# A change to a kernel

A Trainium2 kernel in raw Bass. Each change is traced through the code before it is run; then its result is given, and at the end why.

## The inputs

The reference program's inputs, by name, type and shape:

~~~text
x: float32 [6250, 512]
src: int32 [106250]
dst: int32 [106250]
L0_gnn_W: float32 [512, 512]
L0_gnn_b: float32 [512]
L0_gnn_gamma: float32 [512]
L0_gnn_beta: float32 [512]
L0_ffn_gate_w: float32 [16, 512]
L0_ffn_re_w1: float32 [16, 512, 256]
L0_ffn_re_b1: float32 [16, 256]
L0_ffn_re_w2: float32 [16, 256, 512]
L0_ffn_re_b2: float32 [16, 512]
L0_ffn_se_w1: float32 [2, 512, 256]
L0_ffn_se_b1: float32 [2, 256]
L0_ffn_se_w2: float32 [2, 256, 512]
L0_ffn_se_b2: float32 [2, 512]
~~~

## The kernel

This version passes the check below. Parts that the changes do not touch are left out, as marked.

~~~python
from contextlib import ExitStack
import concourse.bass as bass
from concourse import mybir
F32 = mybir.dt.float32
F16 = mybir.dt.float16
I32 = mybir.dt.int32
ALU = mybir.AluOpType
ACT = mybir.ActivationFunctionType
AX = mybir.AxisListType
P = 128
N = 6250
D = 512
KD = D // P
T = -(-N // P)
NP = T * P
# ... lines 16 to 18 left out
RING = 16
PACK = 2
LAG_PACKS = 3
LAG = (LAG_PACKS + 1) * PACK
CPART, CBLK = 128, 7
# ... lines 24 to 28 left out
YS = 1024.0
EPS = 1e-5
HID = 256
KH = HID // P
EXPERTS = 16
SHARED = 2
NE = EXPERTS + SHARED
TOP = 4
# ... lines 37 to 54 stand in the diff
        def ps(name, shape, dt):
            return ctx.enter_context(nc.psum_tensor(name, shape, dt))
        def sem(name):
            return ctx.enter_context(nc.semaphore(name))
        big = sb("big", [P, T * D], F32)
        x_all = big[:, :].rearrange("p (t d) -> p t d", d=D)
# ... lines 61 to 70 left out
        arena = sb("arena", [P, RING * 2 * D], F16)
# ... lines 72 to 93 left out
        ident = sb("ident", [P, P], F32)
        upper16 = sb("upper16", [P, P], F16)
        ones16 = sb("ones16", [P, P], F16)
        ident16 = sb("ident16", [P, P], F16)
# ... lines 98 to 115 left out
        sel_flat = sel[:, :, :].rearrange("p k n -> p (k n)")
# ... lines 117 to 127 left out
        wex_f = sb("wex_f", [P, 8], F32)
        wex_s = sb("wex_s", [P, 8], I32)
        scl = wex_s[:, :].bitcast(F32)
        scale_w1, scale_w2, scale_h, unscale_1, unscale_2 = (scl[:, i:i + 1] for i in range(5))
        b1c = sb("b1c", [P, NE * KH], F32)
# ... lines 133 to 135 left out
        gate = sb("gate", [P, KD, EXPERTS], F32)
# ... lines 137 to 140 left out
        ve2 = sb("ve2", [P, 2], F32)
        r2 = sb("r2", [P, 2], F32)
# ... lines 143 to 151 stand in the diff
            for shape, dt in specs:
                size = 1
                for q in shape:
                    size *= q
                width = size if dt == F16 else 2 * size
                v = base[:, at:at + width]
                if dt != F16:
                    v = v.bitcast(dt)
                if len(shape) > 1:
                    names = "abcd"[:len(shape)]
                    v = v.rearrange("p (" + " ".join(names) + ") -> p " + " ".join(names), **dict(zip(names, shape)))
                out_views.append(v)
# ... lines 164 to 188 stand in the diff
        s_wused = sem("s_wused")
        s_wlo = sem("s_wlo")
# ... lines 191 to 205 left out
        s_x1 = sem("s_x1")
# ... lines 207 to 209 left out
        s_xn = sem("s_xn")
# ... lines 211 to 219 left out
        s_bc = sem("s_bc")
# ... lines 221 to 229 left out
        s_tok = sem("s_tok")
        s_b2 = sem("s_b2")
# ... lines 232 to 238 stand in the diff
        s_l1 = sem("s_l1")
        s_g = sem("s_g")
        s_hlo = sem("s_hlo")
        s_l2 = sem("s_l2")
        s_y = sem("s_y")
        s_bst0 = sem("s_bst0")
        s_bst1 = sem("s_bst1")
        s_btab = sem("s_btab")
# ... lines 247 to 254 left out
        s_wraw, s_wst, s_xr, s_x1st, s_xnst = [s_wraw0, s_wraw1], [s_wst0, s_wst1], [s_xr0, s_xr1], [s_x1st0, s_x1st1], [s_xnst0, s_xnst1]
        s_wl, s_bst, s_yk, s_fl, s_ost = [s_wl0, s_wl1], [s_bst0, s_bst1], [s_yk0, s_yk1], [s_fl0, s_fl1], [s_ost0, s_ost1]
# ... lines 257 to 261 left out
        s_fd = sem("s_fd")
# ... lines 263 to 301 left out
        s_go = sem("s_go")
        block = ctx.enter_context(nc.Block())
        @block.sync
        def _(sp):
# ... lines 306 to 322 left out
            sp.sem_inc(s_ytab, 1)
            sp.dma_start(b1c[:, :], b1_cols).then_inc(s_b1, 16)
            sp.dma_start(gate[:, :, :], gate_t.rearrange("(k p) e -> p k e", p=P)).then_inc(s_gate, 16)
            def load_raw(e, j):
                sp.dma_start(wraw[:, j, 0, :].rearrange("p (k n) -> p k n", k=KD), w1[bass.ds(e, 1)].rearrange("e (k p) n -> p (e k) n", p=P)).then_inc(s_wraw[j], 16)
                sp.dma_start(wraw[:, j, 1, :].rearrange("p (k n) -> p k n", k=KH), w2[bass.ds(e, 1)].rearrange("e (k p) n -> p (e k) n", p=P)).then_inc(s_wraw[j], 16)
# ... lines 329 to 334 left out
            for j in range(2):
                sp.wait_ge(s_wused, NE + j - 1)
                load_raw(j, j)
            with sp.Fori(0, NE // 2 - 1) as i:
# ... lines 339 to 342 left out
            for j in range(2):
                sp.wait_ge(s_wlo, NE - 1 + j)
# ... lines 345 to 355 stand in the diff
                for j in range(2):
                    sp.wait_ge(s_u, 2 * h + j - 1)
                    sp.dma_start(xr[:, j, :], xt(x, 2 * h + j)).then_inc(s_xr[j], 16)
                    store_rows(2 * h + j - 2, j)
            sp.wait_ge(s_u, T - 2)
            sp.dma_start(xr[:, 0, :], xt(x, T - 1)).then_inc(s_xr[0], 16)
            for t in range(T - 3, T):
                store_rows(t, t % 2)
            for j in range(2):
                sp.wait_ge(s_x1st[j], 16 * ((T + 1 - j) // 2))
                sp.wait_ge(s_xnst[j], 16 * ((T + 1 - j) // 2))
# ... lines 367 to 398 stand in the diff
        def _(pool):
            n = [0]
            def link(ins):
                n[0] += 1
                ins.then_inc(s_pool, 1)
                pool.wait_ge(s_pool, n[0])
            pool.iota(iota_rep[:, :, :], [[1, P], [0, OH]], base=0, channel_multiplier=0,
                      allow_small_or_imprecise_dtypes=True).then_inc(s_const, 1)
            pool.iota(iota16[:, :], [[1, P]], base=0, channel_multiplier=0,
                      allow_small_or_imprecise_dtypes=True).then_inc(s_const, 1)
            pool.iota(iota_t[:, :], [[1, T]], base=0, channel_multiplier=0,
                      allow_small_or_imprecise_dtypes=True).then_inc(s_const, 1)
            pool.iota(tbase[:, :], [[P, T]], base=0, channel_multiplier=0,
                      allow_small_or_imprecise_dtypes=True).then_inc(s_const, 1)
            pool.iota(chunk_id[:, :], [[CPART, CBLK]], base=0, channel_multiplier=1,
                      allow_small_or_imprecise_dtypes=True).then_inc(s_const, 1)
# ... lines 415 to 419 left out
            pool.affine_select(out=ident[:, :], in_=ones[:, :], pattern=[[-1, P]], compare_op=ALU.is_equal,
                               fill=0.0, base=0, channel_multiplier=1).then_inc(s_const, 1)
# ... lines 422 to 434 left out
            pool.sem_inc(s_landed, CPAD)
            def gathers(g, first):
                for q in range(RING // PACK):
                    pool.wait_ge(s_sel, CPAD + g * RING + (q + 1) * PACK)
                    pool.sem_inc(s_go, 1)
                    for k in range(q * PACK, (q + 1) * PACK):
                        pool.indirect_dma_start(rows[:, k, :], None, ytab, bass.IndirectOffsetOnAxis(ap=idx[:, k:k + 1], axis=0)).then_inc(s_gather[q], 16)
                    if q >= LAG_PACKS or not first:
                        pool.wait_ge(s_gather[(q - LAG_PACKS) % (RING // PACK)], (g + 1 if q >= LAG_PACKS else g) * 16 * PACK)
                        pool.sem_inc(s_landed, PACK)
            gathers(0, True)
            with pool.Fori(1, groups) as g:
                gathers(g, False)
            for q in range(RING // PACK - LAG_PACKS, RING // PACK):
                pool.wait_ge(s_gather[q], groups * 16 * PACK)
# ... lines 450 to 503 stand in the diff
                    pool.sem_inc(s_go, 1)
                pool.tensor_copy(idx4[:, j, :], slot_i[:, bass.ds(t, 1), :].rearrange("p a k -> p (a k)")).then_inc(s_i4, 1)
                pool.wait_ge(s_i4, t + 1)
                pool.sem_inc(s_go, 1)
                for k in range(TOP):
                    pool.indirect_dma_start(yk[:, j, k, :], None, btab, bass.IndirectOffsetOnAxis(ap=idx4[:, j, k:k + 1], axis=0)).then_inc(s_yk[j], 16)
# ... lines 510 to 516 left out
        def _(dve):
            n = [0]
            def link(ins):
                n[0] += 1
                ins.then_inc(s_cdve, 1)
                dve.wait_ge(s_cdve, n[0])
# ... lines 523 to 682 left out
            link(nc.vector.tensor_tensor(bn_b[:, :], hmv[:, :, 0], bn_a[:, :], ALU.mult))
            link(nc.vector.tensor_tensor(bn_b[:, :], bcol[:, 2, :], bn_b[:, :], ALU.subtract))
            link(nc.vector.tensor_scalar(c1[:, :], rstd[:, :], 1.0, None, ALU.add))
            link(nc.vector.scalar_tensor_tensor(c2[:, :], mv[:, :, 0], -1.0, rstd[:, :], ALU.mult, ALU.mult))
            dve.sem_inc(s_bn, 1)
            dve.sem_inc(s_hmv, 1)
            def residual(t, j, steady):
# ... lines 690 to 696 stand in the diff
                nc.vector.tensor_tensor(x1[:, j, :], bank[j][:, :], x1[:, j, :], ALU.add).then_inc(s_x1, 1)
                dve.wait_ge(s_x1, t + 1)
                nc.vector.bn_stats(st2[:, j, :], x1[:, j, :]).then_inc(s_st2, 1)
                dve.wait_ge(s_st2, t + 1)
                dve.sem_inc(s_go, 1)
                nc.vector.bn_aggr(mv2[:, j, :], st2[:, j, :]).then_inc(s_mv2, 1)
                dve.wait_ge(s_mv2, t + 1)
                nc.vector.tensor_scalar(ve2[:, j:j + 1], mv2[:, j, 1:2], EPS, None, ALU.add).then_inc(s_ve2, 1)
# ... lines 705 to 729 stand in the diff
            full = [P, T, EXPERTS]
            over = lambda a: a.unsqueeze(2).to_broadcast(full)
            dve.wait_ge(s_lgc, T)
            dve.wait_ge(s_bc, 5)
            link(V.tensor_reduce(vec_a[:, 0, :], logits, AX.X, ALU.max))
            V.tensor_tensor(probs, logits, over(vec_a[:, 0, :]), ALU.subtract).then_inc(s_sub, 1)
# ... lines 736 to 749 left out
            V.tensor_tensor(vec_a, top_v, top_v[:, 0:1, :].to_broadcast([P, TOP, T]), ALU.subtract).then_inc(s_topv, 1)
            dve.wait_ge(s_rank, 1)
            HG = T * EXPERTS // 2
# ... lines 753 to 769 left out
            while step < EXPERTS:
                link(V.tensor_copy(b_e[:, 0:step], a_e[:, 0:step]))
                link(V.tensor_tensor(b_e[:, step:], a_e[:, step:], a_e[:, 0:EXPERTS - step], ALU.add))
# ... lines 773 to 783 stand in the diff
            for k in range(TOP):
                link(V.tensor_tensor(tmp_a, hot[:, k], rank_s, ALU.mult))
                link(V.tensor_reduce(r_f[:, :, k], tmp_a, AX.X, ALU.add))
            link(V.tensor_copy(slot_i, r_f))
            ti = tmp_b.rearrange("p t e -> p (t e)")[:, 0:T * TOP].bitcast(I32).rearrange("p (t k) -> p t k", k=TOP)
# ... lines 789 to 798 left out
            def places(t, wait):
                for k in range(TOP):
                    j = k % 2
                    if wait or k >= 2:
                        dve.wait_ge(s_inv, t * TOP + k - 1)
                    nc.vector.tensor_scalar(oh_r[:, j, :], iota16[:, :], r_f[:, bass.ds(t, 1), k:k + 1].rearrange("p a k -> p (a k)"), None, ALU.is_equal)
                    bcol_tk = b_f[:, bass.ds(t, 1), k:k + 1].rearrange("p a k -> p (a k)")
                    nc.vector.tensor_scalar(oh_b[:, j, 0, :], iota_b, bcol_tk, pcol[:, 0:1], ALU.is_equal, ALU.mult)
                    nc.vector.tensor_scalar(oh_b[:, j, 1, :], iota_b, bcol_tk, iota_t[:, bass.ds(t, 1)], ALU.is_equal, ALU.mult).then_inc(s_ohr, 1)
            places(0, False)
# ... lines 809 to 828 stand in the diff
                    if m == 0 and wait:
                        dve.wait_ge(s_l2, b)
                    nc.vector.tensor_scalar(hh[:, m, :], g_s[:, m, :], scale_h, None, ALU.mult).then_inc(s_hhi, 1)
# ... lines 832 to 872 stand in the diff
            def rows_hi(g, k):
                t = g * GRP + k
                nc.scalar.activation(z[:, k, :], x_all[:, bass.ds(t, 1), :].rearrange("p a d -> p (a d)"), ACT.Identity, bias=ybi[:, bass.ds(t, 1)],
                                     scale=ysc[:, bass.ds(t, 1)]).then_inc(s_z, 1)
                act.wait_ge(s_z, t + 1)
                nc.scalar.activation(yrow[:, k, 0:D], z[:, k, :], ACT.Copy).then_inc(s_yhi, 1)
# ... lines 879 to 889 left out
            def finish_tile(t, par, more=True):
# ... lines 891 to 893 left out
                nc.scalar.activation(agg_s[:, :], agg_b[par][:, :], ACT.Copy, scale=dinv_ys[:, bass.ds(t, 1)]).then_inc(s_aggs, 1)
                act.wait_ge(s_at, t + 2)
                nc.scalar.activation(agg_ts[:, :, :], at_ps[:, :, :], ACT.Copy).then_inc(s_ats, 1)
# ... lines 897 to 907 left out
            def gelu_tile(t, j, steady):
                if steady:
                    act.wait_ge(s_t1, t - 1)
                for m in range(KD):
                    last = nc.scalar.activation(g_tile[:, j, m, :], h_t[:, m, bass.ds(t * P, P)], ACT.Gelu, bias=bn_b[:, m:m + 1], scale=bn_a[:, m:m + 1])
                last.then_inc(s_gelu, 1)
            def norm_row(t, j, steady):
# ... lines 915 to 922 stand in the diff
                    act.wait_ge(s_lg, t - 1)
                nc.scalar.activation(x_ts[:, j], cut(2 + j, KD), ACT.Copy).then_inc(s_xT, 1)
# ... lines 925 to 944 left out
            act.wait_ge(s_sub, 1)
# ... lines 946 to 972 stand in the diff
            nc.tensor.matmul(deg_ps[:, 0:T], ones[0:1, 0:P], ones[0:1, 0:T], start=True, stop=False)
            with pe.Fori(0, NB // 2) as i:
                for k in range(2):
                    pe.wait_ge(s_oh, 4 * i + 2 * k + 2)
                    for c in range(OH):
                        mm = nc.tensor.matmul(deg_ps[:, 0:T], oh_l[:, k, :, c], oh_h[:, k, :, c], start=False, stop=False)
                    mm.then_inc(s_ohused, 1)
            nc.tensor.matmul(deg_ps[:, 0:T], zero16[:, 0:P], zero16[:, 0:T], start=False, stop=True).then_inc(s_deg, 1)
            pe.wait_ge(s_rng, 1)
            for a in range(2):
                mm = nc.tensor.transpose(rt_ps[0:T, a * CPART:(a + 1) * CPART], rng[:, a, :], ident[0:CPART, 0:CPART])
            mm.then_inc(s_rt, 1)
# ... lines 985 to 992 left out
            pe.sem_inc(s_agg, 1)
            pe.sem_inc(s_consumed, RING + CPAD)
# ... lines 995 to 1012 left out
            def turn(t):
                pe.wait_ge(s_aggs, t + 3)
                for k in range(KD):
                    mm = nc.tensor.transpose(at_ps[:, k, :], agg_s[:, k * P:(k + 1) * P], ident[:, :])
                mm.then_inc(s_at, 1)
# ... lines 1018 to 1056 left out
            def gate_logits(t, j, steady):
# ... lines 1058 to 1060 left out
                for m in range(KD):
                    mm = nc.tensor.matmul(bank[4 + j][:, 0:EXPERTS], x_ts[:, j, m, :], gate[:, m, :], start=(m == 0), stop=(m == KD - 1))
# ... lines 1063 to 1085 left out
            HG = T * EXPERTS // 2
            for h in range(2):
                nc.tensor.matmul(bank[h][:, 0:HG], upper16[:, :], mflat[:, h * HG:(h + 1) * HG], start=True, stop=True)
                mm = nc.tensor.matmul(bank[2 + h][:, 0:HG], ones16[:, :], mflat[:, h * HG:(h + 1) * HG], start=True, stop=True)
            mm.then_inc(s_rank, 1)
            nc.tensor.matmul(bank[4][:, 0:2 * RB], zero16[:, 0:P], zero16[:, 0:2 * RB], start=True, stop=False)
            with pe.Fori(0, T) as t:
                for k in range(TOP):
# ... lines 1094 to 1118 stand in the diff
                    for q in range(2):
# ... lines 1120 to 1137 stand in the diff
    from concourse.bass_utils import run_bass_kernel_spmd
    nc = bacc.Bacc("TRN2", target_bir_lowering=False, num_devices=1)
    edges = CPAD * P - EDGES
    dst_rows = np.pad(np.asarray(dst), (0, edges), constant_values=NP).reshape(CPAD, P)
    src_rows = np.pad(np.asarray(src), (0, edges)).reshape(CPAD, P)
    laid = {
        "x": np.pad(np.asarray(x), ((0, NP - N), (0, 0))),
# ... lines 1145 to 1164 left out
~~~

## The check

Each version is built for the chip and then run in the instruction-level simulator with its race detector on. The run must end, and the outputs must be finite and agree with the reference within bounds. A version can fail by a data race, a semaphore race, a deadlock, NaN or inf, wrong values, a read of memory that it has not written, or a refusal by the build. The simulator fills memory that was never written with NaN and refuses most reads of bytes that still belong to an earlier tile.

## Change 1, to the kernel above

~~~diff
--- before.py
+++ after.py
@@ -37,18 +37,18 @@
 SB = 2 * P
 ROUTED_SB = (NP * TOP + EXPERTS * SB) // SB
 SHARED_SB = -(-NP // SB)
-NSB = ROUTED_SB + SHARED * SHARED_SB
 RB = 2 * ROUTED_SB
+UNITS = SHARED * KH
 WL = KD * HID
 MAX_FROM, SPLIT_FROM = 2, 29
-assert NSB % 2 == 0 and KH * D == WL and 2 * (SPLIT_FROM - (MAX_FROM + NE + 1)) > LAG and SPLIT_FROM + NE <= T
+assert ROUTED_SB % 2 == 0 and SHARED == 2 and EXPERTS % 2 == 0 and T == 2 * SHARED_SB - 1 and SHARED_SB % 2 == 1 and KH * D == WL and 2 * (SPLIT_FROM - (MAX_FROM + NE + 1)) > LAG and SPLIT_FROM + NE <= T
 assert CPAD >= CHUNKS + RING - 1 and NB % 2 == 0 and T == GRP * GRP
 def gnn_ffn(nc, x, src_cols, dst_cols, dst_rows, w_t, b_cols, gamma_cols, beta_cols, gate_t, w1, b1_cols, w2, b2, out):
     ytab = nc.dram_tensor("ytab", [NP, 2 * D], F16, kind="Internal").ap()
     x1tab = nc.dram_tensor("x1tab", [NP, D], F32, kind="Internal").ap()
-    xntab = nc.dram_tensor("xntab", [NP, D], F32, kind="Internal").ap()
+    xntab = nc.dram_tensor("xntab", [NP, 2 * D], F16, kind="Internal").ap()
     wtab = nc.dram_tensor("wtab", [NE, P, 4 * WL], F16, kind="Internal").ap()
-    btab = nc.dram_tensor("btab", [NSB * SB, D], F32, kind="Internal").ap()
+    btab = nc.dram_tensor("btab", [ROUTED_SB * SB, D], F32, kind="Internal").ap()
     with ExitStack() as ctx:
         def sb(name, shape, dt):
             return ctx.enter_context(nc.sbuf_tensor(name, shape, dt))
@@ -143,9 +143,9 @@
         nb2 = sb("nb2", [P, 2], F32)
         idx4 = sb("idx4", [P, 2, TOP], I32)
         idx2 = sb("idx2", [P, 2, 2], I32)
-        start_f = sb("start_f", [1, NE + 1], F32)
-        start_i = sb("start_i", [1, NE + 1], I32)
-        eb_i = sb("eb_i", [1, NSB], I32)
+        start_f = sb("start_f", [1, EXPERTS + 1], F32)
+        start_i = sb("start_i", [1, EXPERTS + 1], I32)
+        eb_i = sb("eb_i", [1, ROUTED_SB], I32)
         big16 = big[:, :].bitcast(F16)
         def views(base, specs):
             at, out_views = 0, []
@@ -164,25 +164,30 @@
                 at += width
             return out_views
         logits, wk, slot_i, tok_i = views(wraw[:, :, :, :].rearrange("p a b n -> p (a b n)").bitcast(F16), [
-            ((T, EXPERTS), F32), ((T, TOP), F32), ((T, TOP), I32), ((2 * NSB + 2,), I32)])
+            ((T, EXPERTS), F32), ((T, TOP), F32), ((T, TOP), I32), ((2 * ROUTED_SB + 2,), I32)])
         xr, x1, xn, x_ts, g_tile = views(arena, [((2, D), F32)] * 3 + [((2, KD, P), F32)] * 2)
+        xn_row, b2s = views(arena[:, 12288:], [((2, 2 * D), F16), ((SHARED, D), F32)])
+        x1b = sel_flat.bitcast(F32).rearrange("p (a d) -> p a d", a=2)
         G = (T, EXPERTS)
         (probs, hot, tmp_a, tmp_b, cum_a, cum_b, rank_s, mask16, rev16, top_v, vec_a, vec_b, r_f, b_f, tval,
          oh_r, oh_b, iota_b, pcol, ebt, iota_sb) = views(big16, [
             (G, F32), ((TOP,) + G, F32), (G, F32), (G, F32), (G, F32), (G, F32), (G, F32), (G, F16), (G, F32), ((TOP, T), F32),
             ((TOP, T), F32), ((TOP, T), F32), ((T, TOP), F32), ((T, TOP), F32), ((T,), F32),
-            ((2, P), F16), ((2, 2, RB), F16), ((RB,), F16), ((2,), F32), ((NSB, NE), F32), ((NSB,), F32)])
+            ((2, P), F16), ((2, 2, RB), F16), ((RB,), F16), ((2,), F32), ((ROUTED_SB, EXPERTS), F32), ((ROUTED_SB,), F32)])
         (tot_e, pre_e, pre_e2, blk_e) = views(arena[:, 10240:], [((EXPERTS,), F32), ((EXPERTS,), F32), ((EXPERTS,), F32), ((EXPERTS,), I32)])
-        tok_f = views(arena[:, 11264:], [((2 * NSB + 2,), F32)])[0]
-        wsb, b2r, xg, xh, xl, g_s, hh, hl, y_s = views(big16, [
-            ((2, 4 * WL), F16), ((NE, D), F32), ((2, D), F32), ((2, KD, P), F16), ((2, KD, P), F16),
-            ((KH, SB), F32), ((KH, SB), F16), ((KH, SB), F16), ((2, 2, D), F32)])
-        yk, x1r, sh_r, acc = views(big16, [((2, TOP, D), F32), ((2, D), F32), ((2, SHARED, D), F32), ((2, D), F32)])
+        tok_f = views(arena[:, 11264:], [((2 * ROUTED_SB + 2,), F32)])[0]
+        wsb, b2r, xg, x_hl, g_s, hh, hl, y_s, xs = views(big16, [
+            ((2, 4 * WL), F16), ((EXPERTS, D), F32), ((2, 2 * D), F16), ((2, 2, KD, P), F16),
+            ((KH, SB), F32), ((KH, SB), F16), ((KH, SB), F16), ((2, 2, D), F32), ((2, 2, 2 * D), F16)])
+        yk, x1r, acc, gs_s, hhs, hls = views(arena, [
+            ((2, TOP, D), F32), ((2, D), F32), ((2, D), F32), ((UNITS, SB), F32), ((UNITS, SB), F16), ((UNITS, SB), F16)])
+        half_unscale = wex_f[:, 5:6]
         bank = [ps(f"bank{i}", [P, 512], F32) for i in range(8)]
         deg_ps, rt_ps = bank[0], bank[1]
         agg_b = [bank[2], bank[3]]
         def cut(b, k, w=P):
             return bank[b][:, 0:k * w].rearrange("p (k n) -> p k n", k=k)
+        turned = [[bank[q + 6 * u][:, :].bitcast(F16)[:, 0:D].rearrange("p (k n) -> p k n", k=KD) for u in range(2)] for q in range(2)]
         at_ps, ht_ps, wm_ps = cut(4, KD), cut(5, KD), cut(6, 3)
         s_wraw0 = sem("s_wraw0")
         s_wraw1 = sem("s_wraw1")
@@ -232,7 +237,21 @@
         s_wl0 = sem("s_wl0")
         s_wl1 = sem("s_wl1")
         s_ig = sem("s_ig")
-        s_xg = sem("s_xg")
+        s_xg = [sem(f"s_xg{q}") for q in range(2)]
+        s_b2s = sem("s_b2s")
+        s_x1b = sem("s_x1b")
+        s_xnh = sem("s_xnh")
+        s_xnl = sem("s_xnl")
+        s_xs = [sem(f"s_xs{w}") for w in range(2)]
+        s_st = sem("s_st")
+        s_sxh = sem("s_sxh")
+        s_sxl = sem("s_sxl")
+        s_sl1 = sem("s_sl1")
+        s_sg = sem("s_sg")
+        s_shh = sem("s_shh")
+        s_shl = sem("s_shl")
+        s_sl2 = sem("s_sl2")
+        s_base = sem("s_base")
         s_t = sem("s_t")
         s_xhi = sem("s_xhi")
         s_xlo = sem("s_xlo")
@@ -345,11 +364,12 @@
                 sp.dma_start(wtab[NE - 2 + j], wspl[:, j, :]).then_inc(s_wst[j], 16)
             sp.wait_ge(s_hmv, 1)
             xt = lambda tab, t: tab[bass.ds(t * P, P), :]
+            sp.dma_start(b2s, b2[EXPERTS:NE].unsqueeze(0).to_broadcast([P, SHARED, D])).then_inc(s_b2s, 16)
             def store_rows(t, j):
-                sp.wait_ge(s_x1, t + 1)
-                sp.dma_start(xt(x1tab, t), x1[:, j, :]).then_inc(s_x1st[j], 16)
-                sp.wait_ge(s_xn, t + 1)
-                sp.dma_start(xt(xntab, t), xn[:, j, :]).then_inc(s_xnst[j], 16)
+                sp.wait_ge(s_x1b, t + 1)
+                sp.dma_start(xt(x1tab, t), x1b[:, j, :]).then_inc(s_x1st[j], 16)
+                sp.wait_ge(s_xnl, t + 1)
+                sp.dma_start(xt(xntab, t), xn_row[:, j, :]).then_inc(s_xnst[j], 16)
             for t in range(2):
                 sp.dma_start(xr[:, t, :], xt(x, t)).then_inc(s_xr[t], 16)
             with sp.Fori(1, T // 2) as h:
@@ -367,32 +387,39 @@
                 sp.wait_ge(s_wst[j], 16 * (NE // 2))
             sp.sem_inc(s_atab, 1)
             sp.wait_ge(s_tok, 1)
-            sp.dma_start(b2r[:, :, :], b2.unsqueeze(0).to_broadcast([P, NE, D])).then_inc(s_b2, 16)
+            sp.dma_start(b2r[:, :, :], b2[0:EXPERTS].unsqueeze(0).to_broadcast([P, EXPERTS, D])).then_inc(s_b2, 16)
             for j in range(2):
                 sp.dma_start(wsb[:, j, :], wtab[j]).then_inc(s_wl[j], 16)
+            def load_xs(s, w, nq):
+                sp.dma_start(xs[:, w, 0:nq, :], xntab[bass.ds(s * SB, nq * P), :].rearrange("(q p) d -> p q d", q=nq)).then_inc(s_xs[w], 16)
+            def load_x1(t, q):
+                sp.dma_start(x1r[:, q, :], xt(x1tab, t)).then_inc(s_fl[q], 16)
+            for w in range(2):
+                load_xs(w, w, 2)
+                load_x1(w, w)
             with sp.Fori(1, NE // 2) as i:
                 for j in range(2):
-                    done = sp.value_load(start_i[0:1, bass.ds(2 * i + j - 1, 1)], min_val=1, max_val=NSB)
+                    done = sp.value_load(start_i[0:1, bass.ds(2 * i + j - 1, 1)], min_val=1, max_val=ROUTED_SB)
                     sp.wait_ge(s_l2, done)
                     sp.dma_start(wsb[:, j, :], wtab[bass.ds(2 * i + j, 1)].rearrange("e p n -> p (e n)")).then_inc(s_wl[j], 16)
-            sp.wait_ge(s_btab, 1)
-            def load_f(t, j):
-                sp.dma_start(x1r[:, j, :], xt(x1tab, t)).then_inc(s_fl[j], 16)
-                for q in range(SHARED):
-                    sp.dma_start(sh_r[:, j, q, :], btab[bass.ds((ROUTED_SB + q * SHARED_SB) * SB + t * P, P), :]).then_inc(s_fl[j], 16)
-            def store_f(t, j):
+            def store_out(t, q):
                 sp.wait_ge(s_acc, t + 1)
-                sp.dma_start(xt(out, t), acc[:, j, :]).then_inc(s_ost[j], 16)
-            for t in range(2):
-                load_f(t, t)
-            with sp.Fori(1, T // 2) as h:
-                for j in range(2):
-                    store_f(2 * h + j - 2, j)
-                    load_f(2 * h + j, j)
-            store_f(T - 3, 0)
-            load_f(T - 1, 0)
-            store_f(T - 2, 1)
-            store_f(T - 1, 0)
+                sp.dma_start(xt(out, t), acc[:, q, :]).then_inc(s_ost[q], 16)
+            def refill(s, w, xs_nq, x1_nq):
+                if xs_nq:
+                    sp.wait_ge(s_st, 2 * s)
+                    load_xs(s + 1, w, xs_nq)
+                for q in range(x1_nq):
+                    sp.wait_ge(s_base, 2 * s + q + 1)
+                    load_x1(2 * s + q, q)
+                for q in range(2):
+                    store_out(2 * s - 2 + q, q)
+            with sp.Fori(1, SHARED_SB // 2) as h:
+                for j in range(2):
+                    refill(2 * h + j - 1, j, 2, 2)
+            refill(SHARED_SB - 2, 0, 1, 2)
+            refill(SHARED_SB - 1, 1, 0, 1)
+            store_out(T - 1, 0)
             for j in range(2):
                 sp.wait_ge(s_ost[j], 16 * ((T + 1 - j) // 2))
         @block.gpsimd
@@ -450,54 +477,61 @@
                 pool.sem_inc(s_landed, PACK)
             pool.wait_ge(s_bnv, 1)
             pool.tensor_tensor(bn_a[:, :], bn_v[:, :], mhalf[:, 0:KD], ALU.pow).then_inc(s_bnr, 1)
-            def rstd2(t, j):
+            def rstd2(t, j, steady):
                 pool.wait_ge(s_ve2, t + 1)
                 pool.sem_inc(s_go, 1)
                 pool.tensor_tensor(r2[:, j:j + 1], ve2[:, j:j + 1], mhalf[:, 0:1], ALU.pow).then_inc(s_r2, 1)
+                if steady:
+                    pool.wait_ge(s_x1st[j], 8 * (t - j))
+                    pool.sem_inc(s_go, 1)
+                pool.tensor_tensor(x1b[:, j, :], x1[:, j, :], b2s[:, 0, :], ALU.add).then_inc(s_x1b, 1)
+            pool.wait_ge(s_b2s, 16)
+            link(pool.tensor_tensor(b2s[:, 0, :], b2s[:, 0, :], b2s[:, 1, :], ALU.add))
+            link(pool.tensor_scalar(b2s[:, 0, :], b2s[:, 0, :], 1.0 / SHARED, None, ALU.mult))
             for t in range(2):
-                rstd2(t, t)
+                rstd2(t, t, False)
             with pool.Fori(1, T // 2) as h:
                 for j in range(2):
                     pool.wait_ge(s_nb2, 2 * h + j - 1)
                     pool.sem_inc(s_go, 1)
                     pool.wait_ge(s_xn, 2 * h + j - 1)
                     pool.sem_inc(s_go, 1)
-                    rstd2(2 * h + j, j)
+                    rstd2(2 * h + j, j, True)
             pool.wait_ge(s_xn, T - 2)
-            rstd2(T - 1, 0)
+            rstd2(T - 1, 0, True)
             pool.wait_ge(s_lgc, T)
             pool.iota(rev16, [[0, T], [-1, EXPERTS]], base=EXPERTS, channel_multiplier=0, allow_small_or_imprecise_dtypes=True).then_inc(s_bc, 1)
             pool.iota(iota_b, [[1, RB]], base=0, channel_multiplier=0, allow_small_or_imprecise_dtypes=True).then_inc(s_bc, 1)
             pool.iota(pcol, [[0, 2]], base=0, channel_multiplier=1, allow_small_or_imprecise_dtypes=True).then_inc(s_bc, 1)
-            pool.iota(iota_sb, [[1, NSB]], base=0, channel_multiplier=0, allow_small_or_imprecise_dtypes=True).then_inc(s_bc, 1)
-            pool.iota(tok_f, [[P, 2 * NSB + 2]], base=-RB * P, channel_multiplier=1, allow_small_or_imprecise_dtypes=True).then_inc(s_bc, 1)
+            pool.iota(iota_sb, [[1, ROUTED_SB]], base=0, channel_multiplier=0, allow_small_or_imprecise_dtypes=True).then_inc(s_bc, 1)
+            pool.iota(tok_f, [[P, RB + 2]], base=-RB * P, channel_multiplier=1, allow_small_or_imprecise_dtypes=True).then_inc(s_bc, 1)
             pool.wait_ge(s_tok, 1)
             pool.wait_ge(s_atab, 1)
             def gather(b, j, wait):
                 pool.tensor_copy(idx2[:, j, :], tok_i[:, bass.ds(2 * b, 2)]).then_inc(s_ig, 1)
                 pool.wait_ge(s_ig, b + 1)
                 pool.sem_inc(s_go, 1)
-                if wait:
-                    pool.wait_ge(s_t, b)
-                    pool.sem_inc(s_go, 1)
                 for q in range(2):
-                    pool.indirect_dma_start(xg[:, q, :], None, xntab, bass.IndirectOffsetOnAxis(ap=idx2[:, j, q:q + 1], axis=0)).then_inc(s_xg, 16)
+                    if wait:
+                        pool.wait_ge(s_t, 2 * b + q - 1)
+                        pool.sem_inc(s_go, 1)
+                    pool.indirect_dma_start(xg[:, q, :], None, xntab, bass.IndirectOffsetOnAxis(ap=idx2[:, j, q:q + 1], axis=0)).then_inc(s_xg[q], 16)
             def store_y(b, j):
                 pool.wait_ge(s_y, 2 * b + 4)
                 pool.sem_inc(s_go, 1)
                 pool.dma_start(btab[bass.ds(b * SB, SB), :].rearrange("(q p) d -> p q d", q=2), y_s[:, j, :, :]).then_inc(s_bst[j], 16)
             gather(0, 0, False)
             gather(1, 1, True)
-            with pool.Fori(1, NSB // 2) as h:
+            with pool.Fori(1, ROUTED_SB // 2) as h:
                 for j in range(2):
                     gather(2 * h + j, j, True)
                     store_y(2 * h + j - 2, j)
-            gather(NSB, 0, True)
-            store_y(NSB - 2, 0)
-            store_y(NSB - 1, 1)
+            gather(ROUTED_SB, 0, True)
+            store_y(ROUTED_SB - 2, 0)
+            store_y(ROUTED_SB - 1, 1)
             for j in range(2):
-                pool.wait_ge(s_bst[j], 16 * (NSB // 2))
-            pool.sem_inc(s_btab, 1)
+                pool.wait_ge(s_bst[j], 16 * (ROUTED_SB // 2))
+            pool.sem_inc(s_go, 1)
             def gather4(t, j, wait):
                 if wait:
                     pool.wait_ge(s_acc, t - 1)
@@ -690,7 +724,7 @@
                 dve.wait_ge(s_xr[j], 8 * (t - j) + 16)
                 if steady:
                     dve.wait_ge(s_xn, t - 1)
-                    dve.wait_ge(s_x1st[j], 8 * (t - j))
+                    dve.wait_ge(s_x1b, t - 1)
                 nc.vector.tensor_scalar(x1[:, j, :], xr[:, j, :], c1[:, bass.ds(t, 1)], c2[:, bass.ds(t, 1)], ALU.mult, ALU.add).then_inc(s_u, 1)
                 dve.wait_ge(s_u, t + 1)
                 dve.wait_ge(s_t1, t + 1)
@@ -705,25 +739,34 @@
             def shift(t, j):
                 dve.wait_ge(s_r2, t + 1)
                 nc.vector.scalar_tensor_tensor(nb2[:, j:j + 1], mv2[:, j, 0:1], -1.0, r2[:, j:j + 1], ALU.mult, ALU.mult).then_inc(s_nb2, 1)
+            def low_row(t, j):
+                dve.wait_ge(s_xnh, t + 1)
+                nc.vector.scalar_tensor_tensor(xn_row[:, j, D:2 * D], xn[:, j, :], YS, xn_row[:, j, 0:D], ALU.mult, ALU.subtract).then_inc(s_xnl, 1)
             def keep_logits(t, j):
                 dve.wait_ge(s_lg, t + 1)
                 nc.vector.tensor_copy(logits[:, bass.ds(t, 1), :], bank[4 + j][:, 0:EXPERTS].unsqueeze(1)).then_inc(s_lgc, 1)
             residual(0, 0, False)
             shift(0, 0)
             residual(1, 1, False)
+            low_row(0, 0)
             shift(1, 1)
             residual(2, 0, True)
+            low_row(1, 1)
             shift(2, 0)
             residual(3, 1, True)
+            keep_logits(0, 0)
+            low_row(2, 0)
             shift(3, 1)
-            keep_logits(0, 0)
             with dve.Fori(2, T // 2) as h:
                 for j in range(2):
                     residual(2 * h + j, j, True)
                     keep_logits(2 * h + j - 3, 1 - j)
+                    low_row(2 * h + j - 1, 1 - j)
                     shift(2 * h + j, j)
             residual(T - 1, 0, True)
+            low_row(T - 2, 1)
             shift(T - 1, 0)
+            low_row(T - 1, 0)
             for t in range(T - 4, T):
                 keep_logits(t, t % 2)
             V = nc.vector
@@ -773,11 +816,10 @@
                 a_e, b_e, step = b_e, a_e, 2 * step
             link(V.tensor_tensor(b_e, a_e, tot_e, ALU.subtract))
             link(V.tensor_copy(start_f[:, 0:EXPERTS], b_e[0:1, :]))
-            for q in range(SHARED + 1):
-                link(V.memset(start_f[:, EXPERTS + q:EXPERTS + q + 1], float(ROUTED_SB + q * SHARED_SB)))
+            link(V.memset(start_f[:, EXPERTS:EXPERTS + 1], float(ROUTED_SB)))
             link(V.tensor_copy(start_i[:, :], start_f[:, :]))
-            link(V.tensor_tensor(ebt[0:1], iota_sb[0:1, :].unsqueeze(2).to_broadcast([1, NSB, NE]),
-                                 start_f[:, 0:NE].unsqueeze(1).to_broadcast([1, NSB, NE]), ALU.is_ge))
+            link(V.tensor_tensor(ebt[0:1], iota_sb[0:1, :].unsqueeze(2).to_broadcast([1, ROUTED_SB, EXPERTS]),
+                                 start_f[:, 0:EXPERTS].unsqueeze(1).to_broadcast([1, ROUTED_SB, EXPERTS]), ALU.is_ge))
             link(V.tensor_reduce(iota_sb[0:1, :], ebt[0:1], AX.X, ALU.add))
             link(V.tensor_scalar(eb_i[:, :], iota_sb[0:1, :], 1.0, None, ALU.subtract))
             link(V.scalar_tensor_tensor(rank_s, b_e.unsqueeze(1).to_broadcast(full), float(SB), rank_s, ALU.mult, ALU.add))
@@ -809,20 +851,17 @@
             with dve.Fori(1, T) as t:
                 places(t, True)
             dve.wait_ge(s_inv, T * TOP + 1)
-            for q in range(SHARED):
-                a0 = 2 * (ROUTED_SB + q * SHARED_SB)
-                if q:
-                    link(V.tensor_scalar(tok_f[:, a0:a0 + 2 * SHARED_SB + 2], tok_f[:, a0:a0 + 2 * SHARED_SB + 2], -2.0 * SHARED_SB * P, None, ALU.add))
             link(V.tensor_scalar(tok_f, tok_f, 0.0, float(NP - 1), ALU.max, ALU.min))
             link(V.tensor_copy(tok_f[:, 0:RB], bank[4][:, 0:RB]))
             link(V.scalar_tensor_tensor(tok_f[:, 0:RB], bank[4][:, RB:2 * RB], float(P), tok_f[:, 0:RB], ALU.mult, ALU.add))
             link(V.tensor_copy(tok_i, tok_f))
             dve.sem_inc(s_tok, 1)
             def low_x(b):
-                dve.wait_ge(s_xhi, 2 * b + 2)
                 for q in range(2):
-                    last = nc.vector.scalar_tensor_tensor(xl[:, q], cut(q, KD), YS, xh[:, q], ALU.mult, ALU.subtract)
-                last.then_inc(s_xlo, 1)
+                    dve.wait_ge(s_t, 2 * b + q + 1)
+                    if q == 0:
+                        dve.wait_ge(s_l1, KH * b + 1)
+                    nc.vector.tensor_copy(x_hl[:, q, 1], turned[q][1]).then_inc(s_xlo, 1)
             def hidden(b, wait):
                 for m in range(KH):
                     dve.wait_ge(s_g, 2 * b + m + 3)
@@ -832,41 +871,68 @@
                     dve.wait_ge(s_hhi, 2 * b + m + 1)
                     nc.vector.scalar_tensor_tensor(hl[:, m, :], g_s[:, m, :], scale_h, hh[:, m, :], ALU.mult, ALU.subtract).then_inc(s_hlo, 1)
             def results(b, j, wait):
-                e = dve.value_load(eb_i[0:1, bass.ds(b, 1)], min_val=0, max_val=NE - 1)
+                e = dve.value_load(eb_i[0:1, bass.ds(b, 1)], min_val=0, max_val=EXPERTS - 1)
                 dve.wait_ge(s_l2, b + 1)
                 if wait:
                     dve.wait_ge(s_bst[j], 8 * (b - j))
                 for q in range(2):
                     nc.vector.scalar_tensor_tensor(y_s[:, j, q, :].unsqueeze(1), bank[4 + q][:, :].unsqueeze(1), unscale_2, b2r[:, bass.ds(e, 1), :], ALU.mult, ALU.add).then_inc(s_y, 1)
             dve.wait_ge(s_b2, 16)
+            dve.sem_inc(s_l1, 1)
+            link(V.tensor_scalar(half_unscale, unscale_2, 1.0 / SHARED, None, ALU.mult))
             low_x(0)
             for b in range(2):
                 hidden(b, b > 0)
                 low_x(b + 1)
                 results(b, b, False)
-            with dve.Fori(1, NSB // 2) as h:
+            with dve.Fori(1, ROUTED_SB // 2) as h:
                 for j in range(2):
                     hidden(2 * h + j, True)
                     low_x(2 * h + j + 1)
                     results(2 * h + j, j, True)
-            def combine(t, j, wait):
-                dve.wait_ge(s_fl[j], 24 * (t - j) + 48)
-                if wait:
-                    dve.wait_ge(s_ost[j], 8 * (t - j))
-                V.tensor_tensor(acc[:, j, :], sh_r[:, j, 0, :], sh_r[:, j, 1, :], ALU.add).then_inc(s_fd, 1)
-                dve.wait_ge(s_fd, 5 * t + 1)
-                V.scalar_tensor_tensor(acc[:, j, :], acc[:, j, :], 1.0 / SHARED, x1r[:, j, :], ALU.mult, ALU.add).then_inc(s_fd, 1)
-                dve.wait_ge(s_yk[j], 32 * (t - j) + 64)
+            def low_s(s, nq):
+                for q in range(nq):
+                    dve.wait_ge(s_st, 2 * s + q + 1)
+                    nc.vector.tensor_copy(x_hl[:, q, 1], turned[q][1]).then_inc(s_sxl, 1)
+            def hidden_s(s, units, nq):
+                for u in units:
+                    dve.wait_ge(s_sg, UNITS * s + u + 3)
+                    nc.vector.tensor_scalar(hhs[:, u, 0:nq * P], gs_s[:, u, 0:nq * P], scale_h, None, ALU.mult).then_inc(s_shh, 1)
+                    dve.wait_ge(s_shh, UNITS * s + u + 1)
+                    nc.vector.scalar_tensor_tensor(hls[:, u, 0:nq * P], gs_s[:, u, 0:nq * P], scale_h, hhs[:, u, 0:nq * P], ALU.mult, ALU.subtract).then_inc(s_shl, 1)
+            def base(s, nq, wait):
+                dve.wait_ge(s_sl2, s + 1)
+                for q in range(nq):
+                    dve.wait_ge(s_fl[q], 16 * s + 16)
+                    if wait:
+                        dve.wait_ge(s_ost[q], 16 * s)
+                    V.scalar_tensor_tensor(acc[:, q, :], bank[4 + q][:, :], half_unscale, x1r[:, q, :], ALU.mult, ALU.add).then_inc(s_base, 1)
+            def choices(s, q):
+                t = 2 * s + q
+                dve.wait_ge(s_yk[q], 64 * s + 64)
+                dve.wait_ge(s_base, t + 3)
                 for k in range(TOP):
-                    dve.wait_ge(s_fd, 5 * t + k + 2)
-                    V.scalar_tensor_tensor(acc[:, j, :], yk[:, j, k, :], wk[:, bass.ds(t, 1), k:k + 1].rearrange("p a k -> p (a k)"), acc[:, j, :],
+                    if k:
+                        dve.wait_ge(s_fd, (TOP - 1) * t + k)
+                    V.scalar_tensor_tensor(acc[:, q, :], yk[:, q, k, :], wk[:, bass.ds(t, 1), k:k + 1].rearrange("p a k -> p (a k)"), acc[:, q, :],
                                            ALU.mult, ALU.add).then_inc(s_fd if k < TOP - 1 else s_acc, 1)
-            for t in range(2):
-                combine(t, t, False)
-            with dve.Fori(1, T // 2) as h:
-                for j in range(2):
-                    combine(2 * h + j, j, True)
-            combine(T - 1, 0, True)
+            def step_s(s, nq, next_nq, wait):
+                base(s - 1, 2, wait)
+                choices(s - 1, 0)
+                hidden_s(s, range(0, KH), nq)
+                choices(s - 1, 1)
+                hidden_s(s, range(KH, UNITS), nq)
+                low_s(s + 1, next_nq)
+            low_s(0, 2)
+            hidden_s(0, range(UNITS), 2)
+            low_s(1, 2)
+            step_s(1, 2, 2, False)
+            with dve.Fori(2, SHARED_SB - 2) as s:
+                step_s(s, 2, 2, True)
+            step_s(SHARED_SB - 2, 2, 1, True)
+            step_s(SHARED_SB - 1, 1, 0, True)
+            base(SHARED_SB - 1, 1, True)
+            choices(SHARED_SB - 1, 0)
         @block.scalar
         def _(act):
             act.wait_ge(s_ysc, 1)
@@ -915,8 +981,12 @@
                 act.wait_ge(s_nb2, t + 1)
                 if steady:
                     act.wait_ge(s_t2, t - 1)
+                    act.wait_ge(s_xnl, t - 1)
+                nc.scalar.activation(xn[:, j, :], x1[:, j, :], ACT.Identity, bias=nb2[:, j:j + 1], scale=r2[:, j:j + 1]).then_inc(s_xn, 1)
+                if steady:
                     act.wait_ge(s_xnst[j], 8 * (t - j))
-                nc.scalar.activation(xn[:, j, :], x1[:, j, :], ACT.Identity, bias=nb2[:, j:j + 1], scale=r2[:, j:j + 1]).then_inc(s_xn, 1)
+                act.wait_ge(s_xn, t + 1)
+                nc.scalar.activation(xn_row[:, j, 0:D], xn[:, j, :], ACT.Copy, scale=YS).then_inc(s_xnh, 1)
             def keep_turned(t, j, steady):
                 act.wait_ge(s_t2, t + 1)
                 if steady:
@@ -946,27 +1016,44 @@
             nc.scalar.activation(probs, probs, ACT.Exp).then_inc(s_exp, 1)
             act.wait_ge(s_topv, 1)
             nc.scalar.activation(vec_a, vec_a, ACT.Exp).then_inc(s_exp2, 1)
-            def high_x(b, wait):
-                act.wait_ge(s_t, b + 1)
-                if wait:
-                    act.wait_ge(s_l1, 2 * b)
+            def high_x(b):
                 for q in range(2):
-                    nc.scalar.activation(xh[:, q], cut(q, KD), ACT.Copy, scale=YS).then_inc(s_xhi, 1)
+                    act.wait_ge(s_t, 2 * b + q + 1)
+                    if q == 0:
+                        act.wait_ge(s_l1, KH * b + 1)
+                    nc.scalar.activation(x_hl[:, q, 0], turned[q][0], ACT.Copy).then_inc(s_xhi, 1)
             def gelu(b, wait):
-                e = act.value_load(eb_i[0:1, bass.ds(b, 1)], min_val=0, max_val=NE - 1)
+                e = act.value_load(eb_i[0:1, bass.ds(b, 1)], min_val=0, max_val=EXPERTS - 1)
                 for m in range(KH):
-                    act.wait_ge(s_l1, 2 * b + m + 1)
+                    act.wait_ge(s_l1, 2 * b + m + 2)
                     if wait:
                         act.wait_ge(s_hlo, 2 * b + m - 1)
                     nc.scalar.activation(g_s[:, m, :], bank[2 + m][:, 0:SB], ACT.Gelu, bias=b1c[:, bass.ds(e * KH + m, 1)], scale=unscale_1).then_inc(s_g, 1)
             act.sem_inc(s_g, 2)
             act.wait_ge(s_tok, 1)
-            high_x(0, False)
+            high_x(0)
             gelu(0, False)
-            high_x(1, True)
-            with act.Fori(1, NSB) as b:
+            high_x(1)
+            with act.Fori(1, ROUTED_SB) as b:
                 gelu(b, True)
-                high_x(b + 1, True)
+                high_x(b + 1)
+            def high_s(s, nq):
+                for q in range(nq):
+                    act.wait_ge(s_st, 2 * s + q + 1)
+                    nc.scalar.activation(x_hl[:, q, 0], turned[q][0], ACT.Copy).then_inc(s_sxh, 1)
+            def gelu_s(s, nq):
+                for u in range(UNITS):
+                    act.wait_ge(s_sl1, UNITS * s + u + 1)
+                    nc.scalar.activation(gs_s[:, u, 0:nq * P], bank[2 + u % 2][:, 0:nq * P], ACT.Gelu,
+                                         bias=b1c[:, EXPERTS * KH + u:EXPERTS * KH + u + 1], scale=unscale_1).then_inc(s_sg, 1)
+            act.sem_inc(s_sg, 2)
+            high_s(0, 2)
+            with act.Fori(0, SHARED_SB - 2) as s:
+                gelu_s(s, 2)
+                high_s(s + 1, 2)
+            gelu_s(SHARED_SB - 2, 2)
+            high_s(SHARED_SB - 1, 1)
+            gelu_s(SHARED_SB - 1, 1)
         @block.tensor
         def _(pe):
             pe.wait_ge(s_const, 13)
@@ -1094,25 +1181,31 @@
                     pe.wait_ge(s_ohr, t * TOP + k + 1)
                     nc.tensor.matmul(bank[4][:, 0:2 * RB], oh_r[:, k % 2, :], oh_b[:, k % 2].rearrange("p a b -> p (a b)"), start=False, stop=False).then_inc(s_inv, 1)
             nc.tensor.matmul(bank[4][:, 0:2 * RB], zero16[:, 0:P], zero16[:, 0:2 * RB], start=False, stop=True).then_inc(s_inv, 1)
-            def turn_rows(b):
-                pe.wait_ge(s_xg, 32 * b + 32)
-                for q in range(2):
+            def turn(dst, src):
+                for u in range(2):
                     for m in range(KD):
-                        mm = nc.tensor.transpose(bank[q][:, m * P:(m + 1) * P], xg[:, q, m * P:(m + 1) * P], ident[:, :])
-                mm.then_inc(s_t, 1)
+                        mm = nc.tensor.transpose(dst[u][:, m, :], src[:, u * D + m * P:u * D + (m + 1) * P], ident16[:, :])
+                return mm
+            def turn_rows(b, q):
+                pe.wait_ge(s_xg[q], 16 * b + 16)
+                turn(turned[q], xg[:, q, :]).then_inc(s_t, 1)
+            def halves(w):
+                return (wsb[:, w, 0:2 * WL].rearrange("p (s k n) -> p s k n", s=2, k=KD),
+                        wsb[:, w, 2 * WL:4 * WL].rearrange("p (s k n) -> p s k n", s=2, k=KH))
+            def first_layer(o, w1_parts, m, nq):
+                for k in range(KD):
+                    for u, v in ((0, 0), (0, 1), (1, 0)):
+                        mm = nc.tensor.matmul(o, w1_parts[:, u, k, m * P:(m + 1) * P], x_hl[:, 0:nq, v, k, :], start=(k == 0 and u == 0 and v == 0),
+                                              stop=(k == KD - 1 and u == 1))
+                return mm
             def superblock(b, w):
-                W1 = wsb[:, w, 0:2 * WL].rearrange("p (s k n) -> p s k n", s=2, k=KD)
-                W2 = wsb[:, w, 2 * WL:4 * WL].rearrange("p (s k n) -> p s k n", s=2, k=KH)
-                pe.wait_ge(s_xlo, b + 1)
+                W1, W2 = halves(w)
+                pe.wait_ge(s_xhi, 2 * b + 2)
+                pe.wait_ge(s_xlo, 2 * b + 2)
                 for m in range(KH):
                     pe.wait_ge(s_g, 2 * b + m + 1)
-                    o = bank[2 + m][:, 0:SB].rearrange("p (q n) -> p q n", q=2)
-                    for k in range(KD):
-                        for u, v in ((0, xh), (0, xl), (1, xh)):
-                            mm = nc.tensor.matmul(o, W1[:, u, k, m * P:(m + 1) * P], v[:, :, k, :], start=(k == 0 and u == 0 and v is xh),
-                                                  stop=(k == KD - 1 and u == 1))
-                    mm.then_inc(s_l1, 1)
-                turn_rows(b + 1)
+                    first_layer(bank[2 + m][:, 0:SB].rearrange("p (q n) -> p q n", q=2), W1, m, 2).then_inc(s_l1, 1)
+                turn_rows(b + 1, 0)
                 pe.wait_ge(s_y, 2 * b + 2)
                 for m in range(KH):
                     pe.wait_ge(s_hlo, 2 * b + m + 1)
@@ -1120,18 +1213,59 @@
                         for u, v in ((0, hh), (0, hl), (1, hh)):
                             mm = nc.tensor.matmul(bank[4 + q][:, :], v[:, m, q * P:(q + 1) * P], W2[:, u, m, :], start=(m == 0 and u == 0 and v is hh),
                                                   stop=(m == KH - 1 and u == 1))
+                    if m == 0:
+                        turn_rows(b + 1, 1)
                 mm.then_inc(s_l2, 1)
             pe.wait_ge(s_tok, 1)
             pe.sem_inc(s_y, 2)
-            turn_rows(0)
-            with pe.Fori(0, NE // 2) as i:
+            for q in range(2):
+                turn_rows(0, q)
+            with pe.Fori(0, EXPERTS // 2) as i:
                 for w in range(2):
                     pe.wait_ge(s_wl[w], 16 * i + 16)
                     pe.sem_inc(s_go, 1)
-                    b_from = pe.value_load(start_i[0:1, bass.ds(2 * i + w, 1)], min_val=0, max_val=NSB)
-                    b_to = pe.value_load(start_i[0:1, bass.ds(2 * i + w + 1, 1)], min_val=1, max_val=NSB)
+                    b_from = pe.value_load(start_i[0:1, bass.ds(2 * i + w, 1)], min_val=0, max_val=ROUTED_SB)
+                    b_to = pe.value_load(start_i[0:1, bass.ds(2 * i + w + 1, 1)], min_val=1, max_val=ROUTED_SB)
                     with pe.Fori(b_from, b_to) as b:
                         superblock(b, w)
+            def turn_s(s, w, q):
+                pe.wait_ge(s_xs[w], 8 * (s - w) + 16)
+                turn(turned[q], xs[:, w, q, :]).then_inc(s_st, 1)
+            def shared_block(s, w, nq, next_nq):
+                pe.wait_ge(s_sxh, 2 * s + nq)
+                pe.wait_ge(s_sxl, 2 * s + nq)
+                for u in range(UNITS):
+                    pe.wait_ge(s_sg, UNITS * s + u + 1)
+                    o = bank[2 + u % 2][:, 0:nq * P].rearrange("p (q n) -> p q n", q=nq)
+                    first_layer(o, halves(u // KH)[0], u % KH, nq).then_inc(s_sl1, 1)
+                if next_nq:
+                    turn_s(s + 1, 1 - w, 0)
+                pe.wait_ge(s_base, 2 * s + 2)
+                for u in range(UNITS):
+                    W2 = halves(u // KH)[1]
+                    pe.wait_ge(s_shl, UNITS * s + u + 1)
+                    for q in range(nq):
+                        for part, v in ((0, hhs), (0, hls), (1, hhs)):
+                            mm = nc.tensor.matmul(bank[4 + q][:, :], v[:, u, q * P:(q + 1) * P], W2[:, part, u % KH, :], start=(u == 0 and part == 0 and v is hhs),
+                                                  stop=(u == UNITS - 1 and part == 1))
+                    if u == 1 and next_nq == 2:
+                        turn_s(s + 1, 1 - w, 1)
+                mm.then_inc(s_sl2, 1)
+            pe.wait_ge(s_xhi, 2 * ROUTED_SB + 2)
+            pe.wait_ge(s_xlo, 2 * ROUTED_SB + 2)
+            pe.wait_ge(s_g, KH * ROUTED_SB + 2)
+            pe.wait_ge(s_y, 2 * ROUTED_SB + 2)
+            for w in range(2):
+                pe.wait_ge(s_wl[w], 16 * (NE // 2))
+            pe.sem_inc(s_base, 2)
+            for q in range(2):
+                turn_s(0, 0, q)
+            with pe.Fori(0, SHARED_SB // 2 - 1) as h:
+                for w in range(2):
+                    shared_block(2 * h + w, w, 2, 2)
+            shared_block(SHARED_SB - 3, 0, 2, 2)
+            shared_block(SHARED_SB - 2, 1, 2, 1)
+            shared_block(SHARED_SB - 1, 0, 1, 0)
 def kernel(x, src, dst, L0_gnn_W, L0_gnn_b, L0_gnn_gamma, L0_gnn_beta, L0_ffn_gate_w, L0_ffn_re_w1, L0_ffn_re_b1, L0_ffn_re_w2, L0_ffn_re_b2, L0_ffn_se_w1, L0_ffn_se_b1, L0_ffn_se_w2, L0_ffn_se_b2):
     import numpy as np
     import concourse.bacc as bacc
~~~

### Trace

1. Hunks in order.
- Constants: NSB goes, RB = 2\*ROUTED_SB, UNITS = 4; xntab becomes [NP, 1024] F16, btab covers routed rows only.
- start_i and eb_i shrink to 17 and ROUTED_SB.
- Views: xn_row and b2s at arena 12288; x1b over sel; xs in big16; yk, x1r, acc, gs_s, hhs, hls in arena; half_unscale in wex_f; `turned` over banks 0, 6 and 1, 7.
- Semaphores: s_xg[2], s_b2s, s_x1b, s_xnh, s_xnl, s_xs[2], s_st, s_sxh, s_sxl, s_sl1, s_sg, s_shh, s_shl, s_sl2, s_base.
- SP: b2s load, stores of x1b and xn_row, load_xs, load_x1, refill, store_out.
- Pool: x1b add, gather per q.
- DVE: low_row, low_x as copy, low_s, hidden_s, base, choices.
- ACT: xn_row high half, high_x, high_s, gelu_s.
- PE: fp16 turns, shared_block.

2. Numbers: T = 49, NP = 6272, ROUTED_SB = (25088 + 4096)/256 = 114, RB = 228, SHARED_SB = 25. The assert holds: 114 even, 49 = 2\*25 - 1, 25 odd.

3. Do the views fit? big16 has 50176 elements. wsb ends at 8192, b2r 24576, xg 26624, x_hl 28672, g_s 29696, hh and hl 30720, y_s 34816, xs 38912. Arena has 16384: yk 8192, x1r 10240, acc 12288, gs_s 14336, hhs 15360, hls 16384, an exact fit. xn_row ends at 14336 and b2s at 16384. The routing views end at 25366, below xs.

4. Can b2s or xn_row overwrite ring data that is still landing? Their slots are 12 to 15. The b2s load follows `sp.wait_ge(s_hmv, 1)`. DVE increments s_hmv after reading bn_a, which Pool writes with s_bnr after `pool.wait_ge(s_gather[q], groups * 16 * PACK)`. All gathers have landed. sel's shape and its last reader are in left-out lines; two rows of 512 F32 need 2048 F16, which is RING\*P.

5. Residual phase, t = 4. DVE overwrites x1[0] after s_xn >= 3 and s_x1b >= 3, so ACT and Pool have read tile 2. Pool writes x1b[0] after s_x1st[0] >= 32, two stores (tiles 0 and 2). Its x1 read follows s_ve2 >= 5, which follows s_x1. ACT overwrites xn[0] after s_t2 >= 3 and s_xnl >= 3, then xn_row after s_xnst[0] >= 32. low_row waits s_xnh. The low_row calls are 0, 1, 2, then 3 to 46 in the loop, then 47 and 48. keep_logits runs 0, then 1 to 44, then 45 to 48. Complete.

6. Does low_row(t-1) ahead of shift(t) block? It needs norm_row(t-1), which needs shift(t-1), already issued, and store_rows(t-3), which needs low_row(t-3) and x1b(t-3), both earlier. SP loads xr(t) before store_rows(t-2), after s_u >= t-1. No cycle in the printed lines. The ACT loop's interleaving is left out; keep_logits(0) before shift(3) follows the order the loop already had.

7. Routed gather. turn_rows(b,q) leaves s_t at 2b+q+1. Pool refills xg[q] after s_t >= 2b+q-1, the count of (b-1,q). idx2[j] at b: the previous gather's q = 1 waited s_t >= 2b-2, which is turn(b-2,1), so its gathers are over. gather(114) reads tok_i 228 and 229 of 230; their iota gives 0 to 255, in range of xntab.

8. s_l1 is now raised by DVE and PE. Could a wait be met by the wrong one? DVE adds 1 before low_x(0); PE's first increment follows s_xlo >= 2 and s_xhi >= 2, both behind `s_l1 >= 1`. So the order is fixed. high_x(b+1) waits 2b+3 = 1 + 2(b+1), both first layers of b. gelu waits 2b+m+2, matching.

9. PSUM. turn_rows(b+1,0) writes banks 0 and 6 after s_xhi and s_xlo >= 2b+2, when ACT has read banks 0 and 1 and DVE banks 6 and 7. The interleaved turn on banks 1 and 7 does not touch the open groups in banks 4 and 5; the Trainium skill's PSUM page confines the clearing of written-bits to the transpose's own bank. Transposes there write 2-byte pairs; runs of 128 at aligned starts are even, so they land correctly. Reads of fp16 from PSUM are legal for ACT and DVE.

10. Weights. SP's loop reaches i = 8: slot 0 gets expert 16 after s_l2 >= start[15], slot 1 gets 17 after s_l2 >= start[16] = 114. Index 16 is inside 17. Each slot totals 144, which is what PE waits for. The other entry waits: s_xhi and s_xlo 230 = 2\*115, s_g 230, s_y 230. All reachable.

11. Shared phase on PE. xs[w] for s: s_xs[w] >= 8(s-w)+16; s = 2 gives 32, s = 24 gives 208 = 13 loads. refill(s) waits s_st >= 2s, both turns of s-1, then loads s+1 into that slot. refill runs 1 to 22, 23 (loads xs 24 with one tile), 24. PE blocks run 0 to 21, then 22, 23, 24; ACT gelu_s 0 to 22, 23, 24; DVE steps 1, 2 to 22, 23, 24. All agree.

12. Is x_hl overwritten under first_layer? ACT reaches high_s(s+1) after gelu_s(s,3), which waited s_sl1 >= 4s+4. DVE's low_s(s+1) follows hidden_s(s,3), behind s_sg >= 4s+6. gs_s of s is written after PE's first layer, which waited s_sxl, behind hidden_s(s-1). hhs and hls of s are written after base(s-1) waited s_sl2 >= s. Bank 2+u%2 is rewritten at s_sg >= 4s+u+1, the gelu two units before.

13. s_base, seeded with 2 by PE before any shared work, so before any DVE increment. base(s,q) leaves 2s+q+3. PE's block s waits 2s+2, the end of base(s-1). SP waits 2s+q+1 for base(s-1,q) and reloads x1r. choices waits t+3, its own base; t = 48 waits 51 and gets 51. s_fd runs 3t+1 to 3t+3. acc: base(s) waits s_ost[q] >= 16s; base(24) waits 384, 24 stores, the last being store_out(46) in refill(24), which waits s_base 49 from base(23,0).

14. Deadlock in the shared loop? Block s at turn_s(s+1,0) needs refill(s), which follows store_out of choices(s-2,1), in step s-1. That step ends with low_s(s), which block s had already waited for. Second layer s needs hidden_s(s) units; those need choices(s-1,·), hence gather4, waiting only s_acc >= t-1. It advances.

15. Arithmetic. xn_row carries xn\*1024 split in two halves, as x_hl needed. x1b adds (b2[16]+b2[17])/2, and base multiplies the unit sum by unscale_2/2. b1c columns EXPERTS\*KH+u match the units. half_unscale is written under link before use; whether column 5 of wex_f is otherwise live is left out. The second `turn` in the tensor block rebinds the name after the earlier aggregation calls.

16. Aliases across phases. x1r over g_tile and xs over big are loaded after s_tok, when the gating reads are over. gs_s over xn_row comes after s_atab, behind all s_xnst. yk over xr, x1, xn, x_ts follows the whole routed phase. btab reads follow s_bst 912 = 16\*57 on each parity, waited for by Pool itself.

17. Nothing found breaks. The riskiest new access is the rewrite of x_hl and the turned banks between blocks, closed by `pe.wait_ge(s_sxl, 2 * s + nq)` and ACT's `act.wait_ge(s_sl1, UNITS * s + u + 1)`. The residue is in left-out lines: sel's extent, wex_f's columns, ACT's loop order. The forecast is that the version passes.

Verdict before the run: it passes the check (chance of passing: 83 in 100).

### Result

The version passed the check.

## Why change 1 passed

A near version failed with a data race:

~~~text
PsumBankConflict: PSUM bank conflict (core 0): DVE READ(bank0) and the earlier Activation READ(bank0) both use PSUM bank 0, partitions 0-31, and nothing orders them: the earlier instruction is Activation instruction #787 and engine DVE is only synchronized with Activation instructions through #786.
Prior Instruction I-4102 : ACT Activation wait:S[s_l1]>=1 out=[dt.float16@big_set+26624:[[50176, 128], [1, 512]]] in=[dt.float16@bank0_set:[[1024, 128], [1, 512]], 0, 1, 0] func=ActivationFunctionType.Copy  update:S[s_xhi]++1
[cut]
~~~

From that version to this one:

~~~diff
--- before.py
+++ after.py
@@ -188,5 +188,5 @@
         def cut(b, k, w=P):
             return bank[b][:, 0:k * w].rearrange("p (k n) -> p k n", k=k)
-        turned = [bank[q][:, :].bitcast(F16).rearrange("p (u k n) -> p u k n", u=2, k=KD) for q in range(2)]
+        turned = [[bank[q + 6 * u][:, :].bitcast(F16)[:, 0:D].rearrange("p (k n) -> p k n", k=KD) for u in range(2)] for q in range(2)]
         at_ps, ht_ps, wm_ps = cut(4, KD), cut(5, KD), cut(6, 3)
         s_wraw0 = sem("s_wraw0")
@@ -862,5 +862,5 @@
                     if q == 0:
                         dve.wait_ge(s_l1, KH * b + 1)
-                    nc.vector.tensor_copy(x_hl[:, q, 1], turned[q][:, 1]).then_inc(s_xlo, 1)
+                    nc.vector.tensor_copy(x_hl[:, q, 1], turned[q][1]).then_inc(s_xlo, 1)
             def hidden(b, wait):
                 for m in range(KH):
@@ -894,5 +894,5 @@
                 for q in range(nq):
                     dve.wait_ge(s_st, 2 * s + q + 1)
-                    nc.vector.tensor_copy(x_hl[:, q, 1], turned[q][:, 1]).then_inc(s_sxl, 1)
+                    nc.vector.tensor_copy(x_hl[:, q, 1], turned[q][1]).then_inc(s_sxl, 1)
             def hidden_s(s, units, nq):
                 for u in units:
@@ -1022,5 +1022,5 @@
                     if q == 0:
                         act.wait_ge(s_l1, KH * b + 1)
-                    nc.scalar.activation(x_hl[:, q, 0], turned[q][:, 0], ACT.Copy).then_inc(s_xhi, 1)
+                    nc.scalar.activation(x_hl[:, q, 0], turned[q][0], ACT.Copy).then_inc(s_xhi, 1)
             def gelu(b, wait):
                 e = act.value_load(eb_i[0:1, bass.ds(b, 1)], min_val=0, max_val=EXPERTS - 1)
@@ -1041,5 +1041,5 @@
                 for q in range(nq):
                     act.wait_ge(s_st, 2 * s + q + 1)
-                    nc.scalar.activation(x_hl[:, q, 0], turned[q][:, 0], ACT.Copy).then_inc(s_sxh, 1)
+                    nc.scalar.activation(x_hl[:, q, 0], turned[q][0], ACT.Copy).then_inc(s_sxh, 1)
             def gelu_s(s, nq):
                 for u in range(UNITS):
@@ -1185,5 +1185,5 @@
                 for u in range(2):
                     for m in range(KD):
-                        mm = nc.tensor.transpose(dst[:, u, m, :], src[:, u * D + m * P:u * D + (m + 1) * P], ident16[:, :])
+                        mm = nc.tensor.transpose(dst[u][:, m, :], src[:, u * D + m * P:u * D + (m + 1) * P], ident16[:, :])
                 return mm
             def turn_rows(b, q):
~~~

The easiest break is the pair of copies that split a turned row. ACT runs `nc.scalar.activation(x_hl[:, q, 0], turned[q][0], ACT.Copy)` and DVE runs `nc.vector.tensor_copy(x_hl[:, q, 1], turned[q][1])`. Both start on the same s_t count and s_l1 >= KH \* b + 1, and neither waits for the other.

This is safe only because `bank[q + 6 * u]` puts the high half in bank 0 or 1 and the low half in bank 6 or 7.

The near version cut both halves from `bank[q]`. Its message names DVE READ(bank0) against Activation READ(bank0), partitions 0-31, with the Activation instruction waiting on S[s_l1]>=1 and writing at big_set+26624, where x_hl starts. That is high_x(0), q = 0; the DVE partner is likely low_x(0).

The rule is in the message and in the Trainium skill's PSUM page: two engines must not access one bank and quadrant together, reads against reads included. That page measured an error on every execute for a ScalarE read with a VectorE read. The near version was not run on a chip.

The rewrite is guarded too: PE turns block b+1 only after s_xhi and s_xlo reach 2b+2. The shared phase has the same shape, guarded by s_sxh and s_sxl.

The trace in hindsight. The forecast was right. Step 9 decided it: it places ACT on banks 0 and 1 and DVE on banks 6 and 7. It tested only PE's rewrite, though, and never asked whether the two unordered readers could share a bank. Step 17 then named the rewrite as the riskiest access, so the separation of the readers went unstated.

Step 14 is false in "waiting only s_acc >= t-1": gather4 also waits `pool.wait_ge(s_i4, t + 1)`, met by its own copy, so the conclusion stands.

Steps 4, 6, 15 and 17 rested on left-out lines for sel's extent, ACT's loop order and wex_f's columns. The pass shows that none of these made the check fail; it says nothing about the chip.

To carry over. When a change lets ScalarE and VectorE each read part of one PSUM result with no wait between them, check that the parts lie in different banks or quadrants, since two reads of one bank and quadrant already conflict.
